# A change to a kernel

A Trainium2 kernel in raw Bass for eight cores. Each change is traced through the code before it is run; then its result is given, and at the end why.

## The inputs

From the reference program:

~~~python
kernel_name = 'mk_early_fusion_d1_tok_img256_7d6ab7'
~~~

The reference program's inputs, by name, type and shape, before any split over the cores:

~~~text
x: float32 [4, 256, 64, 64]
txt: float32 [4, 512, 256]
L0_tok_bases: float32 [256, 3]
L0_tok_W_spline: float32 [256, 768]
L0_tok_b_spline: float32 [256]
L0_tok_W_base: float32 [256, 256]
L0_tok_b_base: float32 [256]
L0_attn_t: float32 [4]
L0_attn_w_qkv: float32 [256, 384]
L0_attn_mem_kv: float32 [2, 4, 32, 4]
L0_attn_w_out: float32 [128, 256]
L0_attn_b_out: float32 [256]
L0_attn_g_out: float32 [256]
L0_attn_g_pre: float32 [256]
L0_ffn_W_ih: float32 [1024, 256]
L0_ffn_W_hh: float32 [1024, 256]
L0_ffn_b_ih: float32 [1024]
L0_ffn_b_hh: float32 [1024]
L0_ffn_W_lin: float32 [2, 256]
L0_ffn_b_lin: float32 [2]
L0_ffn_fw_att: float32 [1, 256]
L0_ffn_bw_att: float32 [1, 256]
~~~

## The kernel

This version passes the check below. Parts that the changes do not touch are left out, as marked.

~~~python
import concourse.bass as bass
from concourse import mybir
from contextlib import ExitStack
F32 = mybir.dt.float32
F16 = mybir.dt.float16
I32 = mybir.dt.int32
ALU = mybir.AluOpType
ACT = mybir.ActivationFunctionType
AX = mybir.AxisListType
CORES = 8
P = 128
E = 256
HALVES = E // P
HEADS, DH, MEM = 4, 32, 4
NB = 3
CH = 256
TPC = CH // P
LN_EPS = 1e-5
NORM_MIN = 1e-12
ROOT_E = float(E) ** 0.5
W_SCALE = 2.0 ** 9
H_SCALE = 2.0 ** 10
GATE_SCALE = W_SCALE * H_SCALE
# ... lines 24 to 29 left out
def reach(engine, semaphore, value):
    if value > 0:
        engine.wait_ge(semaphore, value)
def token_phase(nc, keep, args):
    (x, txt, bases, w_spline, b_spline, w_base, b_base, w_qkv, mem_k, mem_v, w_out, b_out, g_out, g_pre,
     w_ih, w_hh, b_ih, b_hh) = args
    rows, xr_words, xr, hid, ident, ones = [keep[k] for k in ("rows", "xr_words", "xr", "hid", "ident", "ones")]
    wih, whh = keep["wih"], keep["whh"]
    T = x.shape[1] + txt.shape[0]
    CI, CT = x.shape[1] // CH, txt.shape[0] // CH
    C = CI + CT
    ORDER = [*range(CI, C), *range(CI)]
    WIDE = 4
    WC = WIDE * P
# ... lines 44 to 49 stand in the diff
        def sem(name):
            return ctx.enter_context(nc.semaphore(name))
        wsp = sb("wsp", [P, 2, NB, HALVES, E], F16)
        wba = sb("wba", [P, HALVES, E])
        wqkv = sb("wqkv", [P, 2, HALVES, 3 * P], F16)
        wo = sb("wo", [P, E])
        hbase = sb("hbase", [P, HALVES, NB])
        gpre = sb("gpre", [P, HALVES])
# ... lines 58 to 61 left out
        mk = sb("mk", [P, MEM])
        mv = sb("mv", [MEM, P])
        head_mask = sb("head_mask", [P, P])
        expo = sb("expo", [P, 2, TPC])
        eps2 = sb("eps2", [P, 2, TPC])
        root_expo = sb("root_expo", [P, WIDE])
        hh_bias = sb("hh_bias", [1, 8 * P])
        mem_e = sb("mem_e", [P, MEM])
        mem_eT = sb("mem_eT", [MEM, P])
# ... lines 71 to 80 stand in the diff
        cw = sb("cw", [P, E])
        cwg = sb("cwg", [P, E])
        xc = [sb(f"xc{i}", [P, HALVES, CH]) for i in range(2)]
        spl = sb("spl", [P, NB, HALVES, CH])
        spl_parts = [sb(f"spl_parts{i}", [P, 2, NB, HALVES, CH], F16) for i in range(2)]
        slu = [sb(f"slu{i}", [P, HALVES, CH]) for i in range(2)]
        un = [sb(f"un{i}", [P, TPC, E]) for i in range(2)]
        unT = sb("unT", [P, 2, HALVES * CH], F16)
        qt = [sb(f"qt{i}", [P, TPC, P]) for i in range(2)]
        ekT_both = sb("ekT_both", [P, 2, WIDE, P])
# ... lines 91 to 98 stand in the diff
        sone = [sb(f"sone{i}", [P, TPC]) for i in range(2)]
        smean = [sb(f"smean{i}", [P, TPC]) for i in range(2)]
        qmax = sb("qmax", [P, TPC * HEADS])
        qsum = sb("qsum", [P, TPC * HEADS])
        sumsq = [sb(f"sumsq{i}", [P, WIDE]) for i in range(3)]
        rn = [sb(f"rn{i}", [P, WIDE]) for i in range(2)]
        wmean = sb("wmean", [P, WIDE, 2])
        wminus = [sb(f"wminus{i}", [P, WIDE]) for i in range(2)]
        wshift = [sb(f"wshift{i}", [P, WIDE]) for i in range(2)]
        wvar = sb("wvar", [P, WIDE])
        wrstd = [sb(f"wrstd{i}", [P, WIDE]) for i in range(2)]
        bank = [ctx.enter_context(nc.psum_tensor(f"bank{i}", [P, 512], F32)) for i in range(8)]
        p_tok = bank[0:2]
        p_uT, p_k, p_q, p_v, p_qT, p_c = bank[2:8]
        p_eT = bank[0:2]
# ... lines 114 to 124 left out
        qT_all, kT_all = hid[:, 0, :], hid[:, 1, :]
        v_all = xr_words[:, 0:T].rearrange("p (t d) -> p t d", d=P)
# ... lines 127 to 135 left out
        wqkv_ready = sem("wqkv_ready")
# ... lines 137 to 145 left out
        mem_exp = sem("mem_exp")
        mem_tr = sem("mem_tr")
        mem_trs = sem("mem_trs")
        x_in = [sem("x_in0"), sem("x_in1")]
        txt_in = [sem(f"txt_in{c}") for c in range(CT)]
# ... lines 151 to 157 left out
        h_taken = sem("h_taken")
        stat_a = sem("stat_a")
        stat_b = sem("stat_b")
        roots_in = sem("roots_in")
        roots = sem("roots")
        small = sem("small")
        un_ready = sem("un_ready")
        s_ready = sem("s_ready")
        uT_psum = sem("uT_psum")
        uT_ready = sem("uT_ready")
        k_psum = sem("k_psum")
        q_psum = sem("q_psum")
        v_psum = sem("v_psum")
        k_kept = sem("k_kept")
        v_kept = sem("v_kept")
        kstep = sem("kstep")
        qstep = sem("qstep")
        qs_ready = sem("qs_ready")
        q_exp = sem("q_exp")
        qn_ready = sem("qn_ready")
        qT_psum = sem("qT_psum")
# ... lines 179 to 185 stand in the diff
        cT_psum = sem("cT_psum")
        cT_ready = sem("cT_ready")
        cw_psum = sem("cw_psum")
        cw_ready = sem("cw_ready")
        y_psum = sem("y_psum")
        sq_ready = sem("sq_ready")
        rn_step = sem("rn_step")
        rn_ready = sem("rn_ready")
# ... lines 194 to 210 left out
        PARTS = ((1, 0), (0, 0), (0, 1))
        SPLINES = (NB - 1, *range(NB - 1))
        POOL_NB = NB - 1
        def chunk(c, width=CH):
            return slice(c * width, (c + 1) * width)
        def tiles(c, per=TPC):
            return slice(c * per, (c + 1) * per)
        LSEG = T // SEGMENTS
        KSEG = WC // LSEG
        assert KSEG * LSEG == WC
        def xr_cols(part, h, j):
# ... lines 222 to 227 stand in the diff
            def load_x(k):
                reach(sp, silu_ready, k - 1)
                reach(sp, spline_ready, (k - 1) * NB)
                sp.dma_start(xc[k % 2][:], x[:, chunk(k)].rearrange("(h p) n -> p h n", p=P)).then_inc(x_in[k % 2], 16)
            sp.dma_start(hbase[:], bases).then_inc(hbase_in, 16)
            load_x(0)
            for j in SPLINES:
                sp.dma_start(wsp32[:, j], w_spline[:, j]).then_inc(wsp_in[j], 16)
            sp.dma_start(wba[:], w_base).then_inc(wba_in, 16)
            def load_text(c):
                sp.dma_start(rows[:, tiles(c), :], txt[chunk(c - CI), :].rearrange("(t p) d -> p t d", p=P))\
                    .then_inc(txt_in[c - CI], 16)
            for dst, src in ((gpre[:], g_pre), (wqkv32, w_qkv)):
                sp.dma_start(dst, src).then_inc(wqkv_in, 16)
            load_text(CI)
            for dst, src in ((bias_rows[0:1, 0, :], b_spline), (bias_rows[0:1, 1, :], b_base)):
                sp.dma_start(dst, src).then_inc(bias_rows_in, 16)
# ... lines 245 to 251 left out
            sp.wait_ge(wqkv_ready, 1)
# ... lines 253 to 255 left out
            for dst, src in ((wo, w_out), (mk, mem_k), (mv, mem_v), (bo, b_out.broadcast_to([P, E])),
                             (go, g_out.broadcast_to([P, E]))):
                sp.dma_start(dst[:], src).then_inc(weights_in, 16)
# ... lines 259 to 266 left out
        def _(pool):
            pool.memset(expo[:, 0, :], -0.5).then_inc(consts, 1)
            pool.memset(expo[:, 1, :], 0.5).then_inc(consts, 1)
            pool.memset(eps2[:, 0, :], LN_EPS).then_inc(consts, 1)
            pool.memset(eps2[:, 1, :], 0.0).then_inc(consts, 1)
            pool.memset(ident[:], 0.0).then_inc(consts, 1)
            pool.memset(ones[:], 1.0).then_inc(consts, 1)
            pool.memset(head_mask[:], 0.0).then_inc(consts, 1)
            pool.memset(root_expo[:], -0.5).then_inc(consts, 1)
            pool.memset(w_row[:], W_SCALE).then_inc(consts, 1)
# ... lines 277 to 284 left out
            def last_feature_out(k):
                pool.wait_ge(lstm_in, 4 * 16)
                w = staged[:, 1, k].rearrange("p m c -> p (m c)")
                pool.tensor_tensor(w, w, wlast, ALU.subtract).then_inc(last_out, 1)
                if k == 0:
                    pool.tensor_tensor(gate_bias, gate_bias, hh_bias[:], ALU.add).then_inc(bias_sum, 1)
            STEPS = 6
            SPLIT = 2 * HALVES * STEPS
            def split_step(n):
                w, k, step = n // (HALVES * STEPS), n // STEPS % HALVES, n % STEPS
                dst, src = (whh, wih)[w], staged[:, w, k]
                half = slice(4 * (1 - step % 2), 4 * (2 - step % 2))
                if n == 0:
                    pool.wait_ge(whh_in, 16)
                if n == HALVES * STEPS:
                    pool.wait_ge(bias_in, 16)
                reach(pool, parts, n)
                if step == 0:
                    ins = pool.tensor_scalar(src[:, 1::4, :], src[:, 1::4, :], 0.5, None, ALU.mult)
                elif step <= 2:
                    ins = pool.tensor_scalar(src[:, half], src[:, half], W_SCALE, None, ALU.mult)
                elif step <= 4:
                    ins = pool.tensor_copy(dst[:, 0, k, half], src[:, half])
                else:
                    ins = pool.tensor_tensor(dst[:, 1, k], src, dst[:, 0, k], ALU.subtract)
                ins.then_inc(parts, 1)
            def splines_low(k):
                reach(pool, tok_psum, k - 1)
                for n, j in enumerate(SPLINES):
                    if n > 0:
                        pool.wait_ge(spline_ready, k * NB + n + 1)
                        pool.tensor_tensor(spl_parts[k % 2][:, 1, j], spl[:, j], spl_parts[k % 2][:, 0, j], ALU.subtract)\
                            .then_inc(low_pool, 1)
            pool.wait_ge(consts, 11 + HEADS)
            pool.wait_ge(wba_in, 16)
            pool.tensor_scalar(wba[:], wba[:], 0.5 * W_SCALE, None, ALU.mult).then_inc(wba_ready, 1)
# ... lines 321 to 342 stand in the diff
            pool.wait_ge(parts, SPLIT)
            for i in range(2):
                pool.memset(wun[i][:, :, E - 1:E], 1.0).then_inc(pad_set, 1)
            pool.memset(xr[:, :, :, 0:LSEG, 0:1], 0.0).then_inc(pad_set, 1)
            for j in range(-2, N):
                if j >= 0:
                    pool.wait_ge(wvar_ready, j + 1)
                    reach(pool, wun_ready, j - 1)
                    pool.tensor_tensor(wrstd[j % 2][:], wvar[:], root_expo[:], ALU.pow).then_inc(wrstd_ready, 1)
                    pool.wait_ge(wrstd_ready, j + 1)
                    pool.tensor_tensor(wshift[j % 2][:], wminus[j % 2][:], wrstd[j % 2][:], ALU.mult).then_inc(wshift_ready, 1)
                if j + 2 < N:
# ... lines 355 to 360 left out
                    pool.tensor_tensor(rn[k % 2][:], sumsq[k % 3][:], root_expo[:], ALU.pow).then_inc(rn_ready, 1)
        @block.scalar
        def _(act):
            def rows_high(c):
                act.wait_ge(uT_psum, c + 1)
                reach(act, v_psum, c)
                act.activation(unT[:, 0], p_uT[:], ACT.Copy).then_inc(uhi_ready, 1)
            def splines(k, c):
# ... lines 369 to 371 left out
                act.activation(slu[k % 2][:], xc[k % 2][:], ACT.Tanh, scale=0.5).then_inc(tanh_ready, 1)
                for n, j in enumerate(SPLINES):
                    reach(act, *((spl_low, k) if n == 0 else (low_pool, k * POOL_NB)))
                    for h in range(HALVES):
                        for dst in (spl[:, j, h, :], spl_parts[k % 2][:, 0, j, h, :]):
                            ins = act.activation(dst, xc[k % 2][:, h, :], ACT.Tanh, scale=hbase[:, h, j:j + 1])
                    ins.then_inc(spline_ready, 1)
                    if n == 0 and c >= 0:
                        rows_high(c)
            act.wait_ge(hbase_ready, 1)
            splines(0, -1)
            act.wait_ge(gpre_ready, 1)
            for h in range(HALVES):
                act.activation(wqkv32[:, h, :], wqkv32[:, h, :], ACT.Copy, scale=gpre[:, h:h + 1]).then_inc(wqkv_step, 1)
            act.wait_ge(wqkv_step, HALVES)
            act.activation(wqkv[:, 0], wqkv32, ACT.Copy).then_inc(wqkv_step, 1)
# ... lines 388 to 423 stand in the diff
            act.wait_ge(pad_set, 3)
            for j in range(-AHEAD, N + 1):
                if 0 <= j < N:
                    act.wait_ge(wshift_ready, j + 1)
                    act.wait_ge(wrstd_ready, j + 1)
                    reach(act, wT_psum, j - 1)
                    for t in range(WIDE):
                        ins = act.activation(wun[j % 2][:, t, 0:E - 1], rows[:, j * WIDE + t, 0:E - 1], ACT.Identity,
                                             bias=wshift[j % 2][:, t:t + 1], scale=wrstd[j % 2][:, t:t + 1])
                    ins.then_inc(wun_ready, 1)
                k = j + AHEAD
                if k < N:
                    act.wait_ge(y_psum, k + 1)
                    reach(act, rn_ready, k - 2)
                    reach(act, sq_ready, k)
                    for t in range(WIDE):
                        ins = act.activation(squares[:, t, :], p_y[t // 2][:, chunk(t % 2, E)], ACT.Square,
                                             accum_out=sumsq[k % 3][:, t:t + 1])
                    ins.then_inc(sq_ready, 1)
                if j >= 1:
                    act.wait_ge(wT_psum, j)
                    for h in range(HALVES):
                        ins = act.activation(xr_cols(0, h, j - 1), by_segment(p_wT[(j - 1) % 2][h]), ACT.Copy, scale=H_SCALE)
                    ins.then_inc(xhi_ready, 1)
        @block.tensor
        def _(pe):
            pe.wait_ge(consts, 11 + HEADS)
            def tokens(k, t):
# ... lines 452 to 458 left out
                for j, h, wp, sp in products:
# ... lines 460 to 463 left out
                    if t == 0 and k == 0 and (j, h, wp, sp) == (SPLINES[1], 0, *PARTS[0]):
                        pe.wait_ge(wsp_ready, NB)
                    if t == 0 and h == 0 and j != SPLINES[0]:
                        if (wp, sp) == PARTS[0]:
                            pe.wait_ge(spline_ready, k * NB + SPLINES.index(j) + 1)
                        elif (wp, sp) == PARTS[2]:
                            pe.wait_ge(low_pool, k * POOL_NB + SPLINES.index(j))
                    mm = pe.matmul(out, spl_parts[k % 2][:, sp, j, h, tok], wsp[:, wp, j, h, :], start=False,
                                   stop=((j, h, wp, sp) == products[-1]))
                return mm
            def turned_queries(c):
                pe.wait_ge(qn_ready, c + 1)
                reach(pe, qT_ready, c)
# ... lines 477 to 496 stand in the diff
                        for j in range(NB):
                            for h in range(HALVES):
                                pe.matmul(p_c[:, 0:E], ones16[:], wsp[:, wp, j, h, :],
                                          start=(wp == 1 and j == 0 and h == 0), stop=False)
                    for r in range(2):
                        mm = pe.matmul(p_c[:, 0:E], w_row[:], bias_rows[0:1, r, :], start=False, stop=(r == 1))
# ... lines 503 to 552 stand in the diff
            pe.wait_ge(cT_ready, 1)
            pe.matmul(p_c[:, P:P + E], cT[:], wo[:], start=True, stop=True).then_inc(cw_psum, 1)
            pe.wait_ge(cw_ready, 1)
            pe.wait_ge(qT_ready, C)
            def out_rows(j, mat, dst, taken, done):
                reach(pe, taken, j)
                for t in range(WIDE):
                    mm = pe.matmul(dst[t // 2][:, chunk(t % 2, E)], qT_all[:, j * WC + t * P:j * WC + (t + 1) * P],
                                   mat[:], start=True, stop=True)
                mm.then_inc(done, 1)
# ... lines 563 to 565 left out
            for j in range(1 - AHEAD, N + 1):
# ... lines 567 to 570 left out
                if j >= 1:
# ... lines 572 to 574 left out
                    for h in range(HALVES):
                        for t in range(WIDE):
                            mm = pe.transpose(p_wT[c % 2][h][:, chunk(t, P)], wun[c % 2][:, t, h * P:(h + 1) * P],
                                              ident[:])
                    mm.then_inc(wT_psum, 1)
        @block.vector
        def _(dve):
            G = TPC * HEADS
            dve.wait_ge(hbase_in, 16)
            dve.tensor_scalar(hbase[:], hbase[:], 0.5, None, ALU.mult).then_inc(hbase_ready, 1)
            def spline_weights(n):
# ... lines 586 to 593 left out
                dve.tensor_tensor(wsp[:, 1, j], wsp32[:, j], wsp[:, 0, j], ALU.subtract).then_inc(wsp_ready, 1)
# ... lines 595 to 607 left out
            dve.tensor_scalar(gpre[:], gpre[:], W_SCALE, None, ALU.mult).then_inc(gpre_ready, 1)
            dve.wait_ge(consts, 11 + HEADS)
            def take(k):
                if k == 0:
                    dve.wait_ge(bias_psum, 1)
                    dve.tensor_scalar(tok_bias[:], p_c[:, 0:E], 1.0 / W_SCALE, None, ALU.mult).then_inc(tok_bias_ready, 1)
                    dve.wait_ge(tok_bias_ready, 1)
                dve.wait_ge(tok_psum, k + 1)
                dve.scalar_tensor_tensor(rows[:, tiles(k), :], p_tok[k % 2][:].rearrange("p (t e) -> p t e", e=E),
                                         1.0 / W_SCALE, tok_bias[:].unsqueeze(1).broadcast_to([P, TPC, E]), ALU.mult,
                                         ALU.add).then_inc(h_taken, 1)
            def rows_low(c):
                dve.wait_ge(uhi_ready, c + 1)
                dve.tensor_tensor(unT[:, 1], p_uT[:], unT[:, 0], ALU.subtract).then_inc(uT_ready, 1)
            def queries(d, q3, qt3):
                dve.wait_ge(q_psum, d + 1)
                dve.tensor_reduce(qmax[:], q3, AX.X, ALU.max).then_inc(qstep, 1)
                dve.wait_ge(qstep, 3 * d + 1)
                reach(dve, qT_psum, d - 1)
                dve.tensor_tensor(qt3, q3, qmax[:].unsqueeze(2).broadcast_to([P, G, DH]), ALU.subtract)\
                    .then_inc(qs_ready, 1)
# ... lines 629 to 690 stand in the diff
                if i < CI:
                    image_parts(i)
                if i == 4:
                    dve.wait_ge(weights_in, 16 * 5)
                    dve.tensor_reduce(kmx[:, C:C + 1], mk[:], AX.X, ALU.max).then_inc(kstep, 1)
                    dve.tensor_scalar(go[:], go[:], ROOT_E, None, ALU.mult)
# ... lines 697 to 715 stand in the diff
            dve.wait_ge(cw_ready, 1)
            dve.tensor_tensor(cwg[:], cw[:], go[:], ALU.mult).then_inc(cwg_ready, 1)
            def xlo(j, h):
                dve.wait_ge(xhi_ready, j + 1)
                return dve.scalar_tensor_tensor(xr_cols(1, h, j), by_segment(p_wT[j % 2][h]), H_SCALE, xr_cols(0, h, j), ALU.mult,
                                                ALU.subtract)
            for j in range(N + 3):
                if j < N:
                    dve.wait_ge(rn_ready, j + 1)
                    dve.wait_ge(yg_psum, j + 1)
                    for t in range(WIDE):
                        row = rows[:, j * WIDE + t, :]
                        ins = dve.scalar_tensor_tensor(row, p_yg[t // 2][:, chunk(t % 2, E)], rn[j % 2][:, t:t + 1], row,
                                                       ALU.mult, ALU.add)
                    ins.then_inc(h1_ready, 1)
                if j >= 3:
                    xlo(j - 3, 0)
                if j < N:
                    dve.wait_ge(h1_ready, j + 1)
                    for t in range(WIDE):
                        dve.bn_stats(stats[:, t, :], rows[:, j * WIDE + t, :]).then_inc(wstat_a, 1)
                if j >= 3:
                    xlo(j - 3, 1).then_inc(xlo_ready, 1)
                if j < N:
                    dve.wait_ge(wstat_a, (j + 1) * WIDE)
                    for t in range(WIDE):
                        dve.bn_aggr(wmean[:, t, :], stats[:, t, :]).then_inc(wstat_b, 1)
                    dve.wait_ge(wstat_b, (j + 1) * WIDE)
# ... lines 744 to 746 left out
                    dve.tensor_scalar(wvar[:], wmean[:, :, 1], LN_EPS, None, ALU.add).then_inc(wvar_ready, 1)
def scan_phase(nc, keep, w_lin, b_lin, fw, bw, out, T):
    xr, hid, ones, rows, ident = [keep[k] for k in ("xr", "hid", "ones", "rows", "ident")]
# ... lines 750 to 752 left out
    S, L = SEGMENTS, T // SEGMENTS
# ... lines 754 to 759 left out
    with ExitStack() as ctx:
        def sb(name, shape, dt=F32):
            return ctx.enter_context(nc.sbuf_tensor(name, shape, dt))
        def sem(name):
            return ctx.enter_context(nc.semaphore(name))
# ... lines 765 to 777 left out
        N = T // OUT
        TILES = OUT // P
        AHEAD = 3
# ... lines 781 to 857 left out
        PARTS = ((1, 0), (0, 0), (0, 1))
# ... lines 859 to 861 left out
        def _(pool):
# ... lines 863 to 865 left out
            pool.tensor_tensor(wd1[:], wlin[:, :, 1], wlin[:, :, 0], ALU.subtract).then_inc(small_ready, 1)
            pool.tensor_tensor(margin[:], blin[:, 0:1], blin[:, 1:2], ALU.subtract).then_inc(small_ready, 1)
            pool.tensor_scalar(nfw[:], fwt[:], -1.0, None, ALU.mult).then_inc(small_ready, 1)
# ... lines 869 to 892 left out
        def _(sp):
# ... lines 894 to 900 left out
        def _(act):
# ... lines 902 to 905 left out
            def gate_fo(h, s, k, n):
                return act.activation(fo[:, h, :, 0:n, 1], gates(s, h, 1)[:, :, k, 0:n], ACT.Sigmoid,
                                      scale=1.0 / GATE_SCALE)
# ... lines 909 to 1190 left out
def build(nc, x, txt, bases, w_spline, b_spline, w_base, b_base, w_qkv, mem_k, mem_v, w_out, b_out, g_out, g_pre,
          w_ih, w_hh, b_ih, b_hh, w_lin, b_lin, fw, bw, out):
    T = x.shape[1] + txt.shape[0]
    L = T // SEGMENTS
    with ExitStack() as ctx:
        def sb(name, shape, dt=F32):
            return ctx.enter_context(nc.sbuf_tensor(name, shape, dt))
        xr_words = sb("xr_words", [P, HALVES * (L + 1) * COLS_X])
        keep = {
            "rows": sb("rows", [P, T // P, E]),
# ... lines 1201 to 1203 left out
            "ident": sb("ident", [P, P]),
# ... lines 1205 to 1216 left out
def layout(inputs):
    import numpy as np
    a = {k: np.asarray(v) for k, v in inputs.items()}
    B, C = a["x"].shape[0], a["x"].shape[1]
# ... lines 1221 to 1262 left out
    for core in range(CORES):
# ... lines 1264 to 1269 left out
def kernel(**inputs):
# ... lines 1271 to 1274 left out
    T = maps[0]["x"].shape[1] + maps[0]["txt"].shape[0]
# ... lines 1276 to 1283 left out
~~~

## The check

Each version is built for the chip and then run in the instruction-level simulator with its race detector on. The run must end, and the outputs must be finite and agree with the reference within bounds. A version can fail by a data race, a semaphore race, a deadlock, NaN or inf, wrong values, a read of memory that it has not written, or a refusal by the build. The simulator fills memory that was never written with NaN and refuses most reads of bytes that still belong to an earlier tile.

## Change 1, to the kernel above

~~~diff
--- before.py
+++ after.py
@@ -44,6 +44,11 @@
     N = T // WC
     AHEAD = 3
     assert N * WC == T
+    EARLY = N - 2
+    BLOCKS = [N - 1, *range(N - 1)]
+    FIRST = EARLY * WC // CH
+    COPIES = "ssvsvsvvv"
+    assert CT * CH == WC and len(COPIES) == N
     with ExitStack() as ctx:
         def sb(name, shape, dt=F32):
             return ctx.enter_context(nc.sbuf_tensor(name, shape, dt))
@@ -71,10 +76,13 @@
         w_row = sb("w_row", [1, P])
         ones16 = sb("ones16", [P, P], F16)
         kmx = sb("kmx", [P, C + 1])
-        kmax = sb("kmax", [P, 1])
-        kneg = sb("kneg", [P, 1])
+        kmax = sb("kmax", [P, 2])
+        kneg = sb("kneg", [P, 2])
         zparts = sb("zparts", [P, N + 1])
-        zsum = sb("zsum", [P, 1])
+        zsum = sb("zsum", [P, 2])
+        ztot = sb("ztot", [P, 1])
+        fade = sb("fade", [P, 1])
+        csum = sb("csum", [P, P])
         zinv = sb("zinv", [P, 1])
         cnorm = sb("cnorm", [P, P])
         cT = sb("cT", [P, P])
@@ -91,8 +99,8 @@
         ekT = [ekT_both[:, 0], ekT_both[:, 1]]
         stats = sb("stats", [P, WIDE, 6])
         mvar = sb("mvar", [P, WIDE, 2])
-        vroot = sb("vroot", [P, 2, TPC])
-        proot = sb("proot", [P, 2, TPC])
+        vroot = [sb(f"vroot{i}", [P, 2, TPC]) for i in range(2)]
+        proot = [sb(f"proot{i}", [P, 2, TPC]) for i in range(2)]
         nrm = sb("nrm", [P, TPC])
         rnrm = sb("rnrm", [P, TPC])
         scl = sb("scl", [P, TPC])
@@ -179,7 +187,12 @@
         qT_ready = sem("qT_ready")
         ek_ready = sem("ek_ready")
         e_psum = sem("e_psum")
-        eT_ready = sem("eT_ready")
+        eT_act = sem("eT_act")
+        eT_dve = sem("eT_dve")
+        kneg_early = sem("kneg_early")
+        fade_ready = sem("fade_ready")
+        csum_ready = sem("csum_ready")
+        early_psum = sem("early_psum")
         c_psum = sem("c_psum")
         zstep = sem("zstep")
         cn_ready = sem("cn_ready")
@@ -222,6 +235,12 @@
             return xr[:, part, h, 0:LSEG, 1 + j * KSEG:1 + (j + 1) * KSEG]
         def by_segment(p_w):
             return p_w[:].rearrange("p (k l) -> p l k", l=LSEG)
+        def slot(c):
+            return 1 if c == C - 1 else 0
+        def slots(c):
+            return slice(slot(c) * TPC, (slot(c) + 1) * TPC)
+        def copied(n):
+            return (eT_act if COPIES[n] == "s" else eT_dve), COPIES[:n + 1].count(COPIES[n])
         block = ctx.enter_context(nc.Block())
         @block.sync
         def _(sp):
@@ -321,22 +340,31 @@
             pool.wait_ge(wba_ready, 1)
             splines_low(0)
             split = 0
-            for i in range(C):
+            def norm_powers(c):
+                pool.wait_ge(roots_in, c + 1)
+                pool.tensor_tensor(proot[slot(c)][:], vroot[slot(c)][:], expo[:], ALU.pow).then_inc(roots, 1)
+            def residual_rows(c):
+                pool.wait_ge(un_ready, c + 1)
+                for t in range(TPC):
+                    row = rows[:, ORDER[c] * TPC + t, :]
+                    pool.tensor_scalar(row, row, sone[c % 2][:, t:t + 1], smean[c % 2][:, t:t + 1], ALU.mult, ALU.add)\
+                        .then_inc(s_ready, 1)
+            for i in range(C - 2):
                 if 1 <= i < CI:
                     splines_low(i)
-                pool.wait_ge(roots_in, i + 1)
-                pool.tensor_tensor(proot[:], vroot[:], expo[:], ALU.pow).then_inc(roots, 1)
-                pool.wait_ge(un_ready, i + 1)
-                for t in range(TPC):
-                    row = rows[:, ORDER[i] * TPC + t, :]
-                    pool.tensor_scalar(row, row, sone[i % 2][:, t:t + 1], smean[i % 2][:, t:t + 1], ALU.mult, ALU.add)\
-                        .then_inc(s_ready, 1)
+                norm_powers(i)
+                residual_rows(i)
                 if 2 <= i < 2 + HALVES:
                     last_feature_out(i - 2)
                 elif i >= 2 + HALVES:
-                    for _ in range(1 if i < CI else 2):
-                        split_step(split)
-                        split += 1
+                    split_step(split)
+                    split += 1
+            norm_powers(C - 2)
+            norm_powers(C - 1)
+            residual_rows(C - 2)
+            split_step(split)
+            residual_rows(C - 1)
+            split += 1
             for n in range(split, SPLIT):
                 split_step(n)
             pool.wait_ge(c_psum, 1)
@@ -388,36 +416,65 @@
             def keys(c):
                 act.wait_ge(k_psum, c + 1)
                 act.activation(kT_all[:, chunk(ORDER[c])], p_k[:, 0:CH], ACT.Copy, scale=1.0 / W_SCALE).then_inc(k_kept, 1)
-            def keys_exp(j):
-                act.activation(kT_all[:, chunk(j, WC)], kT_all[:, chunk(j, WC)], ACT.Exp, bias=kneg[:, 0:1],
-                               accum_out=zparts[:, j:j + 1]).then_inc(ek_ready, 1)
+            def values(c):
+                act.wait_ge(v_psum, c + 1)
+                act.activation(v_all[:, tiles(ORDER[c]), :].rearrange("p t d -> p (t d)"), p_v[:, 0:CH], ACT.Copy,
+                               scale=1.0 / W_SCALE).then_inc(v_kept, 1)
+            def queries_exp(c):
+                act.wait_ge(qs_ready, c + 1)
+                act.activation(qt[c % 2][:], qt[c % 2][:], ACT.Exp, scale=1.0 / W_SCALE).then_inc(q_exp, 1)
+            def keys_exp(n):
+                late = int(n >= EARLY)
+                act.activation(kT_all[:, chunk(BLOCKS[n], WC)], kT_all[:, chunk(BLOCKS[n], WC)], ACT.Exp,
+                               bias=kneg[:, late:late + 1], accum_out=zparts[:, n:n + 1]).then_inc(ek_ready, 1)
+            def keys_copied(n):
+                act.wait_ge(e_psum, n + 1)
+                act.activation(ekT[n % 2].rearrange("p t d -> p (t d)"), p_eT[n % 2][:], ACT.Copy).then_inc(eT_act, 1)
             def queries_kept(c):
                 act.wait_ge(qT_psum, c + 1)
                 act.activation(qT_all[:, chunk(ORDER[c])], p_qT[:, 0:CH], ACT.Copy).then_inc(qT_ready, 1)
-            for i in range(1, C + 2):
-                if i - 2 == C - 1:
-                    keys(C - 1)
-                    act.wait_ge(kstep, C + 3)
-                    act.activation(mem_e[:], mk[:], ACT.Exp, bias=kneg[:, 0:1], accum_out=zparts[:, N:N + 1])\
-                        .then_inc(mem_exp, 1)
-                    keys_exp(0)
+            for i in range(1, C - 1):
                 if i >= 3:
                     queries_kept(i - 3)
-                if 0 <= i - 2 < C:
-                    c = i - 2
-                    if c < C - 1:
-                        keys(c)
-                    act.wait_ge(v_psum, c + 1)
-                    act.activation(v_all[:, tiles(ORDER[c]), :].rearrange("p t d -> p (t d)"), p_v[:, 0:CH], ACT.Copy,
-                                   scale=1.0 / W_SCALE).then_inc(v_kept, 1)
-                    act.wait_ge(qs_ready, c + 1)
-                    act.activation(qt[c % 2][:], qt[c % 2][:], ACT.Exp, scale=1.0 / W_SCALE).then_inc(q_exp, 1)
+                if i >= 2:
+                    keys(i - 2)
+                    values(i - 2)
+                    queries_exp(i - 2)
                 if i < CI:
                     splines(i, i - 1)
-                elif i - 1 < C:
+                else:
                     rows_high(i - 1)
-            for j in range(1, N):
-                keys_exp(j)
+            act.wait_ge(kneg_early, 2)
+            keys_exp(0)
+            keys_exp(1)
+            keys_exp(2)
+            keys(C - 3)
+            values(C - 3)
+            keys_copied(0)
+            queries_kept(C - 4)
+            keys_exp(3)
+            rows_high(C - 2)
+            queries_exp(C - 3)
+            keys_copied(1)
+            keys_exp(4)
+            keys_exp(5)
+            keys(C - 2)
+            rows_high(C - 1)
+            values(C - 2)
+            queries_kept(C - 3)
+            queries_exp(C - 2)
+            keys_copied(3)
+            keys_exp(6)
+            keys(C - 1)
+            values(C - 1)
+            queries_kept(C - 2)
+            keys_copied(5)
+            act.wait_ge(kstep, C + 3)
+            keys_exp(7)
+            keys_exp(8)
+            act.activation(mem_e[:], mk[:], ACT.Exp, bias=kneg[:, 1:2], accum_out=zparts[:, N:N + 1]).then_inc(mem_exp, 1)
+            act.activation(fade[:], kmax[:, 0:1], ACT.Exp, bias=kneg[:, 1:2]).then_inc(fade_ready, 1)
+            queries_exp(C - 1)
             queries_kept(C - 1)
             act.wait_ge(cT_psum, 1)
             act.activation(cT[:], p_c[:, 0:P], ACT.Copy).then_inc(cT_ready, 1)
@@ -477,20 +534,60 @@
                 for t in range(TPC):
                     mm = pe.transpose(p_qT[:, chunk(t, P)], qt[c % 2][:, t, :], ident[:])
                 mm.then_inc(qT_psum, 1)
-            for i in range(C + 1):
+            def turned_rows(c):
+                pe.wait_ge(un_ready, c + 1)
+                for h in range(HALVES):
+                    for t in range(TPC):
+                        mm = pe.transpose(p_uT[:, h * CH + t * P:h * CH + (t + 1) * P],
+                                          un[c % 2][:, t, h * P:(h + 1) * P], ident[:])
+                mm.then_inc(uT_psum, 1)
+            def keys_queries_values(c):
+                pe.wait_ge(uT_ready, c + 1)
+                if c == 0:
+                    pe.wait_ge(wqkv_ready, 1)
+                reach(pe, k_kept, c)
+                for h in range(HALVES):
+                    for wp, up in PARTS:
+                        mm = pe.matmul(p_k[:, 0:CH], wqkv[:, wp, h, P:2 * P], unT[:, up, chunk(h)],
+                                       start=(h == 0 and (wp, up) == PARTS[0]), stop=(h == 1 and (wp, up) == PARTS[2]))
+                mm.then_inc(k_psum, 1)
+                for part, dst, taken, done in ((0, p_q, qs_ready, q_psum), (2, p_v, v_kept, v_psum)):
+                    reach(pe, taken, c)
+                    for t in range(TPC):
+                        for h in range(HALVES):
+                            for wp, up in PARTS:
+                                mm = pe.matmul(dst[:, chunk(t, P)], unT[:, up, h * CH + t * P:h * CH + (t + 1) * P],
+                                               wqkv[:, wp, h, part * P:(part + 1) * P],
+                                               start=(h == 0 and (wp, up) == PARTS[0]),
+                                               stop=(h == 1 and (wp, up) == PARTS[2]))
+                    mm.then_inc(done, 1)
+            def turned_keys(n):
+                pe.wait_ge(ek_ready, n + 1)
+                if n < 2:
+                    pe.wait_ge(h_taken, CI - 1 + n)
+                for t in range(WIDE):
+                    mm = pe.transpose(p_eT[n % 2][:, chunk(t, P)], kT_all[:, BLOCKS[n] * WC + t * P:BLOCKS[n] * WC + (t + 1) * P],
+                                      ident[:])
+                mm.then_inc(e_psum, 1)
+            def context(n):
+                pe.wait_ge(*copied(n))
+                late = n >= EARLY
+                if n == EARLY:
+                    pe.wait_ge(k_kept, C)
+                pe.wait_ge(v_kept, C if late else FIRST)
+                for t in range(WIDE):
+                    mm = pe.matmul((p_k if late else p_c)[:, 0:P], ekT[n % 2][:, t, :], v_all[:, BLOCKS[n] * WIDE + t, :],
+                                   start=(n in (0, EARLY) and t == 0), stop=(n in (EARLY - 1, N - 1) and t == WIDE - 1))
+                return mm
+            for i in range(C - 1):
                 k = i - 1
                 if 0 <= k < CI:
                     reach(pe, h_taken, k - 1)
                     if k == 0:
                         pe.wait_ge(wba_ready, 1)
                     tokens(k, 0)
-                if 0 <= i - 1 < C:
-                    pe.wait_ge(un_ready, i)
-                    for h in range(HALVES):
-                        for t in range(TPC):
-                            mm = pe.transpose(p_uT[:, h * CH + t * P:h * CH + (t + 1) * P],
-                                              un[(i - 1) % 2][:, t, h * P:(h + 1) * P], ident[:])
-                    mm.then_inc(uT_psum, 1)
+                if i >= 1:
+                    turned_rows(i - 1)
                 if k == 0:
                     pe.wait_ge(bias_rows_in, 2 * 16)
                     for wp in (1, 0):
@@ -503,50 +600,39 @@
                     mm.then_inc(bias_psum, 1)
                 if 0 <= k < CI:
                     tokens(k, 1).then_inc(tok_psum, 1)
-                if 0 <= i - 1 < C:
-                    pe.wait_ge(uT_ready, i)
-                    if i == 1:
-                        pe.wait_ge(wqkv_ready, 1)
-                    reach(pe, k_kept, i - 1)
-                    for h in range(HALVES):
-                        for wp, up in PARTS:
-                            mm = pe.matmul(p_k[:, 0:CH], wqkv[:, wp, h, P:2 * P], unT[:, up, chunk(h)],
-                                           start=(h == 0 and (wp, up) == PARTS[0]), stop=(h == 1 and (wp, up) == PARTS[2]))
-                    mm.then_inc(k_psum, 1)
-                    for part, dst, taken, done in ((0, p_q, qs_ready, q_psum), (2, p_v, v_kept, v_psum)):
-                        reach(pe, taken, i - 1)
-                        for t in range(TPC):
-                            for h in range(HALVES):
-                                for wp, up in PARTS:
-                                    mm = pe.matmul(dst[:, chunk(t, P)], unT[:, up, h * CH + t * P:h * CH + (t + 1) * P],
-                                                   wqkv[:, wp, h, part * P:(part + 1) * P],
-                                                   start=(h == 0 and (wp, up) == PARTS[0]),
-                                                   stop=(h == 1 and (wp, up) == PARTS[2]))
-                        mm.then_inc(done, 1)
+                if i >= 1:
+                    keys_queries_values(i - 1)
                 if i >= 2:
                     turned_queries(i - 2)
-            pe.wait_ge(h_taken, CI)
+            turned_keys(0)
+            turned_keys(1)
+            turned_rows(C - 2)
+            context(0)
+            turned_keys(2)
+            keys_queries_values(C - 2)
+            turned_rows(C - 1)
+            turned_queries(C - 3)
+            context(1)
+            turned_keys(3)
+            context(2)
+            turned_keys(4)
+            keys_queries_values(C - 1)
+            turned_queries(C - 2)
+            context(3)
+            turned_keys(5)
+            context(4)
+            turned_keys(6)
+            context(5)
+            context(6).then_inc(early_psum, 1)
             pe.wait_ge(uT_ready, C)
             pe.wait_ge(mem_exp, 1)
             pe.transpose(p_mem[0:MEM, 0:P], mem_e[:], ident[:]).then_inc(mem_tr, 1)
-            pe.wait_ge(v_kept, C)
-            for j in range(N + 1):
-                if j < N:
-                    pe.wait_ge(ek_ready, j + 1)
-                    reach(pe, eT_ready, j - 1)
-                    for t in range(WIDE):
-                        mm = pe.transpose(p_eT[j % 2][:, chunk(t, P)], kT_all[:, j * WC + t * P:j * WC + (t + 1) * P],
-                                          ident[:])
-                    mm.then_inc(e_psum, 1)
-                if j == 0:
-                    pe.wait_ge(mem_trs, 1)
-                    pe.matmul(p_c[:, 0:P], mem_eT[:], mv[:], start=True, stop=False)
-                else:
-                    pe.wait_ge(eT_ready, j)
-                    for t in range(WIDE):
-                        mm = pe.matmul(p_c[:, 0:P], ekT[(j - 1) % 2][:, t, :], v_all[:, (j - 1) * WIDE + t, :],
-                                       start=False, stop=(j == N and t == WIDE - 1))
-            mm.then_inc(c_psum, 1)
+            turned_keys(7)
+            turned_keys(8)
+            context(7)
+            pe.wait_ge(mem_trs, 1)
+            pe.matmul(p_k[:, 0:P], mem_eT[:], mv[:], start=False, stop=False)
+            context(8).then_inc(c_psum, 1)
             turned_queries(C - 1)
             pe.wait_ge(cn_ready, 1)
             pe.transpose(p_c[:, 0:P], cnorm[:], ident[:]).then_inc(cT_psum, 1)
@@ -629,62 +715,69 @@
             def keys_max(d):
                 dve.wait_ge(k_kept, d + 1)
                 dve.tensor_reduce(kmx[:, d:d + 1], kT_all[:, chunk(ORDER[d])], AX.X, ALU.max).then_inc(kstep, 1)
-            for i in range(1, C + 2):
+            def row_stats(c):
+                here = rows[:, tiles(ORDER[c]), :]
+                if c < CT:
+                    dve.wait_ge(txt_in[c], 16)
+                else:
+                    dve.wait_ge(h_taken, c - CT + 1)
+                for t in range(TPC):
+                    dve.bn_stats(stats[:, slot(c) * TPC + t, :], here[:, t, :]).then_inc(stat_a, 1)
+                dve.wait_ge(stat_a, (c + 1) * TPC)
+                for t in range(TPC):
+                    dve.bn_aggr(mvar[:, slot(c) * TPC + t, :], stats[:, slot(c) * TPC + t, :]).then_inc(stat_b, 1)
+                dve.wait_ge(stat_b, (c + 1) * TPC)
+                dve.tensor_tensor(vroot[slot(c)][:], mvar[:, slots(c), 1].unsqueeze(1).broadcast_to([P, 2, TPC]), eps2[:],
+                                  ALU.add).then_inc(roots_in, 1)
+            def normed_rows(c):
+                here = rows[:, tiles(ORDER[c]), :]
+                root = proot[slot(c)]
+                dve.wait_ge(roots, c + 1)
+                dve.tensor_tensor(nrm[:], root[:, 0, :], root[:, 1, :], ALU.mult).then_inc(small, 1)
+                reach(dve, s_ready, (c - 1) * TPC)
+                dve.tensor_scalar(sone[c % 2][:], root[:, 0, :], 1.0, None, ALU.add).then_inc(small, 1)
+                dve.wait_ge(small, c * 6 + 1)
+                dve.tensor_scalar(nrm[:], nrm[:], NORM_MIN / ROOT_E, None, ALU.max).then_inc(small, 1)
+                dve.scalar_tensor_tensor(smean[c % 2][:], mvar[:, slots(c), 0], -1.0, root[:, 0, :], ALU.mult,
+                                         ALU.mult).then_inc(small, 1)
+                dve.wait_ge(small, c * 6 + 3)
+                dve.reciprocal(rnrm[:], nrm[:]).then_inc(small, 1)
+                dve.wait_ge(small, c * 6 + 5)
+                dve.tensor_tensor(scl[:], rnrm[:], root[:, 0, :], ALU.mult).then_inc(small, 1)
+                dve.wait_ge(small, c * 6 + 6)
+                reach(dve, uT_psum, c - 1)
+                for t in range(TPC):
+                    ins = dve.tensor_scalar(un[c % 2][:, t, :], here[:, t, :], mvar[:, slot(c) * TPC + t, 0:1],
+                                            scl[:, t:t + 1], ALU.subtract, ALU.mult)
+                ins.then_inc(un_ready, 1)
+            q3 = p_q[:, 0:CH].rearrange("p (g d) -> p g d", d=DH)
+            def qt3(d):
+                return qt[d % 2][:].rearrange("p t (g d) -> p (t g) d", d=DH)
+            def queries_share(d):
+                dve.wait_ge(q_exp, d + 1)
+                dve.tensor_reduce(qsum[:], qt3(d), AX.X, ALU.add).then_inc(qstep, 1)
+                dve.wait_ge(qstep, 3 * d + 2)
+                dve.reciprocal(qsum[:], qsum[:]).then_inc(qstep, 1)
+                dve.wait_ge(qstep, 3 * d + 3)
+                dve.tensor_tensor(qt3(d), qt3(d), qsum[:].unsqueeze(2).broadcast_to([P, G, DH]), ALU.mult)\
+                    .then_inc(qn_ready, 1)
+            def keys_copied(n):
+                dve.wait_ge(e_psum, n + 1)
+                dve.tensor_copy(ekT[n % 2].rearrange("p t d -> p (t d)"), p_eT[n % 2][:]).then_inc(eT_dve, 1)
+            for i in range(1, C - 1):
                 c = i - 1
-                if 0 <= c < C:
-                    here = rows[:, tiles(ORDER[c]), :]
-                    if c < CT:
-                        dve.wait_ge(txt_in[c], 16)
-                    else:
-                        dve.wait_ge(h_taken, c - CT + 1)
-                    for t in range(TPC):
-                        dve.bn_stats(stats[:, t, :], here[:, t, :]).then_inc(stat_a, 1)
-                    dve.wait_ge(stat_a, (c + 1) * TPC)
-                    for t in range(TPC):
-                        dve.bn_aggr(mvar[:, t, :], stats[:, t, :]).then_inc(stat_b, 1)
-                    dve.wait_ge(stat_b, (c + 1) * TPC)
-                    dve.tensor_tensor(vroot[:], mvar[:, 0:TPC, 1].unsqueeze(1).broadcast_to([P, 2, TPC]), eps2[:],
-                                      ALU.add).then_inc(roots_in, 1)
+                row_stats(c)
                 d = i - 2
-                q3 = p_q[:, 0:CH].rearrange("p (g d) -> p g d", d=DH)
-                qt3 = qt[d % 2][:].rearrange("p t (g d) -> p (t g) d", d=DH)
-                if 0 <= d < C - 1:
-                    queries(d, q3, qt3)
+                if d >= 0:
+                    queries(d, q3, qt3(d))
                     keys_max(d)
-                elif d == C - 1:
-                    keys_max(d)
-                    dve.wait_ge(kstep, C + 1)
-                    dve.tensor_reduce(kmax[:], kmx[:], AX.X, ALU.max).then_inc(kstep, 1)
-                    dve.wait_ge(kstep, C + 2)
-                    dve.tensor_scalar(kneg[:], kmax[:], -1.0, None, ALU.mult).then_inc(kstep, 1)
-                    queries(d, q3, qt3)
-                if 0 <= c < C:
-                    dve.wait_ge(roots, c + 1)
-                    dve.tensor_tensor(nrm[:], proot[:, 0, :], proot[:, 1, :], ALU.mult).then_inc(small, 1)
-                    reach(dve, s_ready, (c - 1) * TPC)
-                    dve.tensor_scalar(sone[c % 2][:], proot[:, 0, :], 1.0, None, ALU.add).then_inc(small, 1)
-                    dve.wait_ge(small, c * 6 + 1)
-                    dve.tensor_scalar(nrm[:], nrm[:], NORM_MIN / ROOT_E, None, ALU.max).then_inc(small, 1)
-                    dve.scalar_tensor_tensor(smean[c % 2][:], mvar[:, 0:TPC, 0], -1.0, proot[:, 0, :], ALU.mult,
-                                             ALU.mult).then_inc(small, 1)
-                    dve.wait_ge(small, c * 6 + 3)
-                    dve.reciprocal(rnrm[:], nrm[:]).then_inc(small, 1)
-                    dve.wait_ge(small, c * 6 + 5)
-                    dve.tensor_tensor(scl[:], rnrm[:], proot[:, 0, :], ALU.mult).then_inc(small, 1)
-                    dve.wait_ge(small, c * 6 + 6)
-                    reach(dve, uT_psum, c - 1)
-                    for t in range(TPC):
-                        ins = dve.tensor_scalar(un[c % 2][:, t, :], here[:, t, :], mvar[:, t, 0:1], scl[:, t:t + 1],
-                                                ALU.subtract, ALU.mult)
-                    ins.then_inc(un_ready, 1)
-                if 0 <= d < C:
-                    dve.wait_ge(q_exp, d + 1)
-                    dve.tensor_reduce(qsum[:], qt3, AX.X, ALU.add).then_inc(qstep, 1)
-                    dve.wait_ge(qstep, 3 * d + 2)
-                    dve.reciprocal(qsum[:], qsum[:]).then_inc(qstep, 1)
-                    dve.wait_ge(qstep, 3 * d + 3)
-                    dve.tensor_tensor(qt3, qt3, qsum[:].unsqueeze(2).broadcast_to([P, G, DH]), ALU.mult)\
-                        .then_inc(qn_ready, 1)
+                if d == FIRST:
+                    dve.tensor_reduce(kmax[:, 0:1], kmx[:, 0:FIRST], AX.X, ALU.max).then_inc(kneg_early, 1)
+                    dve.wait_ge(kneg_early, 1)
+                    dve.tensor_scalar(kneg[:, 0:1], kmax[:, 0:1], -1.0, None, ALU.mult).then_inc(kneg_early, 1)
+                normed_rows(c)
+                if d >= 0:
+                    queries_share(d)
                 if i == 1:
                     dve.wait_ge(wqkv_step, HALVES + 1)
                     dve.tensor_tensor(wqkv[:, 1], wqkv32, wqkv[:, 0], ALU.subtract).then_inc(wqkv_ready, 1)
@@ -697,19 +790,52 @@
                     dve.tensor_scalar(bo[:], bo[:], 1.0 / HEADS, None, ALU.mult)
                 if CT <= i < C:
                     take(i - CT)
-                if 0 <= c < C:
-                    rows_low(c)
+                rows_low(c)
+            row_stats(C - 2)
+            take(CI - 1)
+            row_stats(C - 1)
+            normed_rows(C - 2)
+            queries(C - 3, q3, qt3(C - 3))
+            keys_max(C - 3)
+            rows_low(C - 2)
+            normed_rows(C - 1)
+            queries_share(C - 3)
+            keys_copied(2)
+            queries(C - 2, q3, qt3(C - 2))
+            rows_low(C - 1)
+            keys_copied(4)
+            keys_max(C - 2)
+            queries_share(C - 2)
+            keys_max(C - 1)
+            dve.wait_ge(kstep, C + 1)
+            dve.tensor_reduce(kmax[:, 1:2], kmx[:], AX.X, ALU.max).then_inc(kstep, 1)
+            dve.wait_ge(kstep, C + 2)
+            dve.tensor_scalar(kneg[:, 1:2], kmax[:, 1:2], -1.0, None, ALU.mult).then_inc(kstep, 1)
+            queries(C - 1, q3, qt3(C - 1))
+            keys_copied(6)
             dve.wait_ge(mem_tr, 1)
             dve.tensor_copy(mem_eT[:], p_mem[0:MEM, 0:P]).then_inc(mem_trs, 1)
-            for j in range(N):
-                dve.wait_ge(e_psum, j + 1)
-                dve.tensor_copy(ekT[j % 2].rearrange("p t d -> p (t d)"), p_eT[j % 2][:]).then_inc(eT_ready, 1)
-            dve.tensor_reduce(zsum[:], zparts[:], AX.X, ALU.add).then_inc(zstep, 1)
-            dve.wait_ge(zstep, 1)
-            dve.reciprocal(zinv[:], zsum[:]).then_inc(zstep, 1)
+            keys_copied(7)
+            keys_copied(8)
+            queries_share(C - 1)
+            dve.wait_ge(ek_ready, N)
+            dve.wait_ge(mem_exp, 1)
+            dve.tensor_reduce(zsum[:, 0:1], zparts[:, 0:EARLY], AX.X, ALU.add).then_inc(zstep, 1)
+            dve.tensor_reduce(zsum[:, 1:2], zparts[:, EARLY:N + 1], AX.X, ALU.add).then_inc(zstep, 1)
             dve.wait_ge(zstep, 2)
+            dve.wait_ge(fade_ready, 1)
+            dve.scalar_tensor_tensor(ztot[:], zsum[:, 0:1], fade[:, 0:1], zsum[:, 1:2], ALU.mult, ALU.add)\
+                .then_inc(zstep, 1)
+            dve.wait_ge(zstep, 3)
+            dve.reciprocal(zinv[:], ztot[:]).then_inc(zstep, 1)
+            dve.wait_ge(zstep, 4)
+            dve.wait_ge(early_psum, 1)
+            dve.tensor_scalar(csum[:], p_c[:, 0:P], fade[:, 0:1], None, ALU.mult).then_inc(csum_ready, 1)
             dve.wait_ge(c_psum, 1)
-            dve.scalar_tensor_tensor(cnorm[:], p_c[:, 0:P], zinv[:, 0:1], head_mask[:], ALU.mult, ALU.mult)\
+            dve.wait_ge(csum_ready, 1)
+            dve.tensor_tensor(csum[:], csum[:], p_k[:, 0:P], ALU.add).then_inc(csum_ready, 1)
+            dve.wait_ge(csum_ready, 2)
+            dve.scalar_tensor_tensor(cnorm[:], csum[:], zinv[:, 0:1], head_mask[:], ALU.mult, ALU.mult)\
                 .then_inc(cn_ready, 1)
             dve.wait_ge(cw_psum, 1)
             dve.tensor_tensor(cw[:], p_c[:, P:P + E], bo[:], ALU.add).then_inc(cw_ready, 1)
~~~

### Trace

1. The diff, in order.
 - Constants EARLY, BLOCKS, FIRST, COPIES and an assert.
 - `kmax`, `kneg`, `zsum` widen to [P, 2]; `ztot`, `fade`, `csum` are new; `vroot` and `proot` become pairs.
 - `eT_ready` becomes `eT_act` and `eT_dve`; `kneg_early`, `fade_ready`, `csum_ready`, `early_psum` are new.
 - Helpers `slot`, `slots`, `copied`.
 - Pool: last two chunks unrolled, one split step between them.
 - ACT: loop ends at i=16, then a hand-ordered tail with exps and some `ekT` copies.
 - PE: same loop end; early context in `p_c` (bank 7), late context in `p_k` (bank 3).
 - DVE: tail for chunks 16 and 17, early maximum, faded merge of two sums.

2. Sizes. The assert needs N = 9, so T = 4608, C = 18, CT = 2, CI = 16. ORDER is 16, 17, 0..15; EARLY = 7; FIRST = 14; BLOCKS = 8, 0..7. Blocks n=0..6 hold chunks 16, 17, 0..11, exactly c = 0..13. Block n=7 is c = 14, 15 and n=8 is c = 16, 17. The indices agree.

3. Is the early maximum read before `kmx` column 13 is complete? DVE reduces `kmx[:, 0:FIRST]` at d=14 without a `kstep` wait. `keys_max(13)` was issued at i=15; after it, on the same queue, `normed_rows(14)` waits on `small` for instructions issued later. The Trainium skill page on PSUM says VectorE queues are strict FIFO, and the kernel's `go` and `bo` scalings, which increment nothing, rely on such later waits. Column 14, just written, lies outside the slice. The next wait, `kneg_early` 1, protects the negation; ACT waits for 2.

4. In-place exps. `keys_exp(0..6)` overwrite kT chunks whose `keys_max` reads precede `kneg_early` 2. ACT's own Copy writes are ordered through `k_kept`, DVE and back. The late ones wait `kstep` C+3 = 21: 18 maxima, one for `mk`, the final maximum, the negation. DVE waits 19 before the final reduce, so no increment can be mistaken for another.

5. Row statistics. Only c=17 uses slot 1; `stats` and `mvar` have WIDE = 4 tiles, so slices 2:4 fit. `row_stats(16)` writes slot 0 after `normed_rows(15)` on DVE; Pool read the old `vroot` before `roots` 16, which that call waited for. Pool writes `proot[0]` for 16 after `roots_in` 17, after DVE's reads. `row_stats(17)` needs `h_taken` 16, from `take(15)` directly before it. `small` gains six per chunk, so waits at 6c+1, +3, +5, +6 still hold. `normed_rows(17)` waits `s_ready` 32, from `residual_rows(15)`, before reusing `sone[1]`. Pool split: 12 steps in i=4..15, one in the tail, then 13..23; all 24 run once.

6. Could the tail deadlock? After the loops PE has done rows and products through 15 and queries through 14.
 - `turned_keys(0)`, `(1)` need `h_taken` 15 and 16 plus `ek_ready` 1 and 2: ACT gives exps 0..2 at once.
 - DVE reaches `un_ready` 17; PE turns rows 16. ACT does keys and values 15, copy 0 (`e_psum` 1), queries_kept 14, exp 3, rows_high 16. DVE does queries 15 (`q_psum` 16 from the loop), keys_max 15, rows_low 16, normed 17.
 - PE products 16 need `uT_ready` 17, `k_kept` 16, `qs_ready` 16, `v_kept` 16, all given. ACT exp of queries 15 lets DVE share 15; PE query turn 15 needs `qn_ready` 16 and `qT_ready` 15.

7. Middle and end of the tail. ACT copy 1 frees context(1); DVE copy 2 has `e_psum` 3. ACT exps 4, 5 release transposes 4. ACT keys 16 and rows_high 17 follow products 16 and rows 17; DVE queries 16, rows_low 17, copy 4 (`e_psum` 5) follow. Products 17 need `uT_ready` 18, `k_kept` 17, `qs_ready` 17, `v_kept` 17: met. Query turn 16 needs share 16, which needs only ACT's exp 16. Copy 3 has `e_psum` 4, copy 5 has 6, and exp 6 precedes transposes 6. ACT's last stop, `kstep` 21, needs `k_kept` 18 from its earlier keys 17. PE then waits `mem_exp`, DVE `mem_tr`, PE `mem_trs`, each set before its waiter blocks its producer. No cycle remains.

8. `ekT` and banks 0, 1. `copied(n)` gives eT_act 1, 2, 3, 4 for n=0, 1, 3, 5 and eT_dve 1..5 for n=2, 4, 6, 7, 8, matching issue order on both engines. Each `turned_keys(n)` follows `context(n-2)`, which waited for copy n-2, so the bank is free. Copy n waits `e_psum` n+1, issued after context n-2; the Trainium skill page on TensorE states that MATMULs start and complete in program order, so overwriting `ekT[n % 2]` is safe. For tokens, bank 0 ended with k=14 (`h_taken` 15), bank 1 with k=15 (16).

9. Accumulation. Does another start clear either sum? In bank 7 `context(0)` starts, contexts 1..6 add, and nothing else writes there before `cn_ready`; the bias read ended before `h_taken` 16. In bank 3 `context(7)` starts after `k_kept` 18, the memory product adds with start=False, `context(8)` stops. The Trainium skill on PSUM says a matmul without `first_mm` adds where the bit is set, which holds for the same columns and all quadrants. Early `v_all` reads need `v_kept` 14, late ones 18.

10. DVE reads bank 7 after `early_psum` while PE writes bank 3, a different bank; it reads bank 3 after `c_psum`, when PE writes only `p_qT` until `cn_ready`. Later users of bank 3 follow `cw_ready`, later on DVE. The `csum` add takes one SBUF and one PSUM tensor, legal for VectorE.

11. Arithmetic. Early terms use exp(k - m0), late ones and memory exp(k - m1), with m1 including all columns. `fade` = exp(m0 - m1) is at most 1, so finite. `zparts` 0:7 is faded, 7:10 holds n=7, 8 and memory at index 9. DVE waits `ek_ready` 9, `mem_exp`, `fade_ready`, and `zstep` 2, 3, 4; each new tile has its writer before its read. The ratio equals the old softmax.

12. Queries. `qstep` runs 3d+1, +2, +3 with queries and share strictly alternating through 17, ending at 54. `qt[1]` for d=17 waits `qT_psum` 16. Query share 17 may now run after `c_psum`, beside Pool's `wun` memsets; where `wun` lies is left out, but PE reads `qt` after `c_psum` in both versions.

13. Space grows by roughly 600 bytes per partition, mostly `csum` at 512; the total cannot be formed. Weighing everything, no fault was followed to a failure. The riskiest new access is ACT's early in-place exp of `kT_all`, closed by `act.wait_ge(kneg_early, 2)`. The forecast is a pass, the remaining doubt lying in aliases on lines left out.

Verdict before the run: it passes the check (chance of passing: 87 in 100).

### Result

The version passed the check. It also gave the right result on a Trainium2 chip.

## Why change 1 passed

A near version failed with a data race:

~~~text
RaceCondition: Single-core race (core 0)
READ(csum) without proper synchronization with prior op WRITE(csum) which is DVE instruction #439, but this READ is only synchronized with DVE instructions through #438.
Prior Instruction I-3806 : DVE TensorScalarPtr wait:S[early_psum]>=1 out=[dt.float32@csum_set:[[128, 128], [1, 128]]] in=[dt.float32@bank7_set:[[512, 128], [1, 128]], dt.float32@fade_set:[[1, 128], [1, 1]]] op0=AluOpType.mult reverse0=False op1=AluOpType.bypass reverse1=False apply_transpose=False is_tensor_scalar_addr=False is_scalar_tensor_tensor=False is_tensor_tensor_scan=False negate_second_output=False  update:S[csum_ready]++1
[cut]
~~~

From that version to this one:

~~~diff
--- before.py
+++ after.py
@@ -833,4 +833,5 @@
             dve.tensor_scalar(csum[:], p_c[:, 0:P], fade[:, 0:1], None, ALU.mult).then_inc(csum_ready, 1)
             dve.wait_ge(c_psum, 1)
+            dve.wait_ge(csum_ready, 1)
             dve.tensor_tensor(csum[:], csum[:], p_k[:, 0:P], ALU.add).then_inc(csum_ready, 1)
             dve.wait_ge(csum_ready, 2)
~~~

The tightest spot is the new merge in the DVE tail. `dve.tensor_scalar(csum[:], p_c[:, 0:P], fade[:, 0:1], ...)` writes `csum`, and the next DVE instruction reads it as an input of the add with `p_k[:, 0:P]`. `dve.wait_ge(csum_ready, 1)` keeps that right.

The near version lacks only that line. Its message names I-3806, DVE instruction #439, as the write. The later read of `csum` is synchronized only through #438. The earlier `zstep` 4 wait precedes the write, and `c_psum` is raised by PE after `context(8)`, which never observes `csum`. The wait for `csum_ready` 2 follows the add and is too late for it, though it protects the read in `cnorm`.

The deciding rule is in the Trainium skill's VectorE page, and the message agrees: queue order and the pipeline drain do not make a VectorE read-after-write safe, so a wait or an explicit drain is needed between the two.

The remaining new orders hold too. `kneg_early` 2 precedes the in-place exps, `k_kept` 18 precedes the late sum in bank 3, and each `ekT` reuse follows its context matmuls. The near version was not run on a chip.

The trace in hindsight. The forecast was right. Steps 6 to 9 closed the deadlock, slot and bank risks. For `csum`, step 11 offers only "each new tile has its writer before its read" and lists no `csum_ready` wait, so the near version's risk was not really tested.

Step 7 has three false statements:
- "ACT's last stop, `kstep` 21": ACT later waits for `qs_ready` 18, `qT_psum` 18 and `cT_psum` 1.
- "ACT exps 4, 5 release transposes 4": `ek_ready` 5 needs only exps 0 to 4.
- "which needs only ACT's exp 16": DVE must first pass copy 4 (`e_psum` 5) and `keys_max(16)` (`k_kept` 17).

None of them creates a cycle. The doubts in steps 12 and 13 about aliases and space rested on left-out lines; the pass settles them for the simulator and build, and the chip run gave the right result.

To carry over. When a change splits a VectorE computation into a write and a read of a new SBUF tile, check for a wait on the increment of the writer or of a later VectorE compute instruction, or an explicit drain, between them. A wait on another engine's semaphore does not serve unless that increment is itself ordered after the write.
